# Interleaved row numbering for the routed state and the expert results in DRAM, and pacing of the row gathers ahead of the expert jobs

A Trainium2 kernel in Tile, reviewed for correctness before it was run.

## The reference

~~~python
import numpy as np
import jax
import jax.numpy as jnp
def _softmax(x, axis=-1):
    return jax.nn.softmax(x, axis=axis)
def _gelu(x):
    return jax.nn.gelu(x, approximate=True)
def _silu(x):
    return jax.nn.silu(x)
def _sigmoid(x):
    return jax.nn.sigmoid(x)
def _layernorm(x, axis=-1, eps=1e-05):
    m = jnp.mean(x, axis=axis, keepdims=True)
    v = jnp.var(x, axis=axis, keepdims=True)
    return (x - m) / jnp.sqrt(v + eps)
def _scatter_add(tgt, idx, src, axis=0):
    return tgt.at[idx].add(src)
def _segment_sum(src, seg, n):
    return jax.ops.segment_sum(src, seg, n)
kernel_name = 'mk_sandwich_d1_jaxref_r4_2899e7'
def setup_inputs(seed: int=0):
    np.random.seed(seed)
    _w = jnp.asarray
    def _L0_attn_setup():
        import jax, jax.numpy as jnp
        import numpy as np
        B, S, DIM, HD = (64, 200, 256, 128)
        BASE = 10000.0
        def _rope(t, cos, sin):
            tr = t[..., 0::2]
            ti = t[..., 1::2]
            rr = tr * cos - ti * sin
            ri = tr * sin + ti * cos
            return jnp.stack([rr, ri], axis=-1).reshape(t.shape)
        key = jax.random.key(seed)
        ks = jax.random.split(key, 5)
        x = jax.random.normal(ks[0], (B, S, DIM), jnp.float32)
        si = DIM ** (-0.5)
        so = HD ** (-0.5)
        wq = jax.random.normal(ks[1], (HD, DIM), jnp.float32) * si
        wk = jax.random.normal(ks[2], (HD, DIM), jnp.float32) * si
        wv = jax.random.normal(ks[3], (HD, DIM), jnp.float32) * si
        wo = jax.random.normal(ks[4], (DIM, HD), jnp.float32) * so
        return {'x': x, 'wq': wq, 'wk': wk, 'wv': wv, 'wo': wo}
    _L0_attn_in = _L0_attn_setup()
    def _L0_ffn_setup():
        import jax, jax.numpy as jnp
        import numpy as np
        EPS = 1e-09
        RMS_EPS = 1e-06
        TOP_K = 2
        LOOPS = 2
        def _rmsnorm(x, w):
            var = jnp.mean(x * x, axis=-1, keepdims=True)
            return x * jax.lax.rsqrt(var + RMS_EPS) * w
        def _swiglu(x, w1, w3, w2):
            h = jax.nn.silu(x @ w1) * (x @ w3)
            return h @ w2
        key = jax.random.key(seed)
        ks = jax.random.split(key, 5)
        B, S, D, F, E = (4, 512, 256, 512, 8)
        z = jax.random.normal(ks[0], (B, S, D), dtype=jnp.float32)
        norm_w = jnp.ones((D,), dtype=jnp.float32)
        router_w = jax.random.normal(ks[1], (D, E), dtype=jnp.float32) * 0.02
        w1 = jax.random.normal(ks[2], (E, D, F), dtype=jnp.float32) * 0.02
        w3 = jax.random.normal(ks[3], (E, D, F), dtype=jnp.float32) * 0.02
        w2 = jax.random.normal(ks[4], (E, F, D), dtype=jnp.float32) * 0.02
        return {'z': z, 'norm_w': norm_w, 'router_w': router_w, 'w1': w1, 'w3': w3, 'w2': w2}
    _L0_ffn_in = _L0_ffn_setup()
    _d = {'L0_attn_x': _L0_attn_in['x'], 'L0_attn_wq': _L0_attn_in['wq'], 'L0_attn_wk': _L0_attn_in['wk'], 'L0_attn_wv': _L0_attn_in['wv'], 'L0_attn_wo': _L0_attn_in['wo'], 'L0_ffn_norm_w': _L0_ffn_in['norm_w'], 'L0_ffn_router_w': _L0_ffn_in['router_w'], 'L0_ffn_w1': _L0_ffn_in['w1'], 'L0_ffn_w3': _L0_ffn_in['w3'], 'L0_ffn_w2': _L0_ffn_in['w2']}
    _x0 = _d['L0_attn_x']
    _d['L0_attn_x'] = jax.random.normal(jax.random.fold_in(jax.random.key(seed), 1), (2, 2048, 256), dtype=_x0.dtype)
    del _x0
    return _d
def reference(L0_attn_x, L0_attn_wq, L0_attn_wk, L0_attn_wv, L0_attn_wo, L0_ffn_norm_w, L0_ffn_router_w, L0_ffn_w1, L0_ffn_w3, L0_ffn_w2):
    def _L0_attn_ref(x, wq, wk, wv, wo):
        import jax, jax.numpy as jnp
        import numpy as np
        B, S, DIM, HD = (64, 200, 256, 128)
        BASE = 10000.0
        def _rope(t, cos, sin):
            tr = t[..., 0::2]
            ti = t[..., 1::2]
            rr = tr * cos - ti * sin
            ri = tr * sin + ti * cos
            return jnp.stack([rr, ri], axis=-1).reshape(t.shape)
        hd = wq.shape[0]
        seq = x.shape[1]
        q = jnp.einsum('bsd,hd->bsh', x, wq)
        k = jnp.einsum('bsd,hd->bsh', x, wk)
        v = jnp.einsum('bsd,hd->bsh', x, wv)
        inv_freq = 1.0 / BASE ** (jnp.arange(0, hd, 2, dtype=jnp.float32) / hd)
        t = jnp.arange(seq - 1, dtype=jnp.float32)
        ang = t[:, None] * inv_freq[None, :]
        cos, sin = (jnp.cos(ang), jnp.sin(ang))
        apply_rope = lambda z: jnp.concatenate([z[:, :1], _rope(z[:, 1:], cos, sin)], axis=1)
        q = apply_rope(q)
        k = apply_rope(k)
        scale = float(np.sqrt(hd))
        w = jax.nn.softmax(jnp.einsum('bqh,bkh->bqk', q, k) / scale, axis=-1)
        out = jnp.einsum('bqk,bkh->bqh', w, v)
        return jnp.einsum('bsh,dh->bsd', out, wo)
    def _L0_ffn_ref(z, norm_w, router_w, w1, w3, w2):
        import jax, jax.numpy as jnp
        import numpy as np
        EPS = 1e-09
        RMS_EPS = 1e-06
        TOP_K = 2
        LOOPS = 2
        def _rmsnorm(x, w):
            var = jnp.mean(x * x, axis=-1, keepdims=True)
            return x * jax.lax.rsqrt(var + RMS_EPS) * w
        def _swiglu(x, w1, w3, w2):
            h = jax.nn.silu(x @ w1) * (x @ w3)
            return h @ w2
        B, S, D = z.shape
        E = router_w.shape[-1]
        T = B * S
        for _ in range(LOOPS):
            z_norm = _rmsnorm(z, norm_w)
            logits = z_norm @ router_w
            scores = jax.nn.softmax(logits, axis=-1)
            topk_vals, topk_idx = jax.lax.top_k(scores, TOP_K)
            topk_vals = topk_vals / (jnp.sum(topk_vals, axis=-1, keepdims=True) + EPS)
            cw = jnp.sum(jax.nn.one_hot(topk_idx, E, dtype=z.dtype) * topk_vals[..., None], axis=-2)
            flat_z = z_norm.reshape(T, D)
            flat_cw = cw.reshape(T, E)
            mixed = jnp.zeros((T, D), dtype=z.dtype)
            for e in range(E):
                mixed = mixed + flat_cw[:, e:e + 1] * _swiglu(flat_z, w1[e], w3[e], w2[e])
            z = z + mixed.reshape(B, S, D)
        return z
    x = L0_attn_x
    x = x + _layernorm(_L0_attn_ref(_layernorm(x, axis=-1), L0_attn_wq, L0_attn_wk, L0_attn_wv, L0_attn_wo), axis=-1)
    x = x + _layernorm(_L0_ffn_ref(_layernorm(x, axis=-1), L0_ffn_norm_w, L0_ffn_router_w, L0_ffn_w1, L0_ffn_w3, L0_ffn_w2), axis=-1)
    return x
_drawn_inputs = setup_inputs
def setup_inputs(seed=0):
    import zlib
    import numpy as np
    out = dict(_drawn_inputs(seed))
    spreads = {'L0_ffn_norm_w': (1.0, 0.6)}
    factors = {'L0_ffn_router_w': 4.253, 'L0_ffn_w1': 3.705, 'L0_ffn_w3': 3.655, 'L0_ffn_w2': 3.656}
    for name, (base, spread) in spreads.items():
        noise = np.random.default_rng([zlib.crc32(name.encode()), seed]).standard_normal(out[name].shape)
        drawn = base * np.exp(spread * noise) if base else spread * noise
        out[name] = jnp.asarray(drawn.astype(out[name].dtype))
    for name, factor in factors.items():
        out[name] = (out[name] * factor).astype(out[name].dtype)
    return out
~~~

## The kernel before

This version deadlocked:

~~~text
DeadlockException: Deadlock detected!
Tile xg_8203 (needed by I-8206, InstDMACopy from kernel.py::762) is waiting for a slot of tag 'xg' (without tag= or offset=, a tile's tag is its name) of pool 'rows' (bufs=2); all of that tag's slots are held by xg_8089, xg_8145.
If the tiles on a line above must be live at the same time, raise bufs= for their tag or give some of them another tag.
  line 1362, in kernel: with tile.TileContext(nc) as tc:
~~~

Parts that the change does not touch are left out, as marked.

~~~python
import itertools
import math
from contextlib import ExitStack
import concourse.bass as bass
import concourse.tile as tile
from concourse import mybir
from concourse._compat import with_exitstack
from concourse.masks import make_identity
F32 = mybir.dt.float32
I32 = mybir.dt.int32
BF16 = mybir.dt.bfloat16
AF = mybir.ActivationFunctionType
ALU = mybir.AluOpType
AX = mybir.AxisListType
PSUM = bass.MemoryType.PSUM
DRAM = bass.MemoryType.DRAM
P = 128
G = 4
LN_EPS = 1e-5
RMS_EPS = 1e-6
TOPK_EPS = 1e-9
LOOPS = 2
TOP_K = 2
# ... lines 24 to 40 left out
):
    nc = tc.nc
    ctx.enter_context(tc.manual_schedule())
    B, S, D = x.shape
    HD = wq.shape[0]
    E, _, F = w1.shape
    ND = D // P
    NF = F // P
    TB = G * P
    NT = S // P
    NBS = S // TB
    NB = B * NBS
    SCALE = 1.0 / math.sqrt(HD)
    T = B * NT
    NX = TOP_K * T + E - 1
    SPLIT = NT + 2
    GROUPS = ((0, SPLIT), (SPLIT, T))
    NM = max(t1 - t0 for t0, t1 in GROUPS)
    FULL = TOP_K * SPLIT
    WHOLE = FULL - (E - 1)
    Z = D + E
    WE = 2 * ND * F + NF * Z
    R = D + 1
# ... lines 64 to 68 left out
    const = ctx.enter_context(tc.tile_pool(name="const", bufs=1, **left))
    wpool = ctx.enter_context(tc.tile_pool(name="experts", bufs=1, **left))
    small = ctx.enter_context(tc.tile_pool(name="small", bufs=4, **left))
    dram = ctx.enter_context(tc.tile_pool(name="scratch", bufs=1, space=DRAM))
    bigs = [ctx.enter_context(ExitStack()) for _ in range(B)]
    x1d = [
        dram.tile([P, 2, D], F32, name=f"x1d{i}", tag=f"x1d{i}") for i in range(T // 2)
    ]
    given = [
        dram.tile([(NX + 2 * T) * P, Z if l < LOOPS - 1 else D], F32, name=f"given{l}", tag=f"given{l}")
        for l in range(LOOPS)
    ]
    zd = [dram.tile([T * P, R], F32, name=f"zd{l}", tag=f"zd{l}") for l in range(LOOPS)]
    def zrows(l, i):
        return zd[l][2 * i * P : 2 * (i + 1) * P, :].rearrange("(t p) d -> p t d", p=P)
    ident = const.tile([P, P], F32, name="ident")
    make_identity(nc, ident)
    neg_half = const.tile([P, NM], F32, name="neg_half")
    nc.gpsimd.memset(neg_half, -0.5)
    ones = const.tile([P, max(P, E * NM)], F32, name="ones")
    nc.gpsimd.memset(ones, 1.0)
    before = const.tile([P, P], F32, name="before")
    order = const.tile([P, E, NM], F32, name="order")
    steps = const.tile([P, E, NM], F32, name="steps")
    tiles_i = const.tile([P, NX, E], F32, name="tiles_i")
    index = const.tile([P, E], F32, name="index")
    spare = const.tile([P, NX], F32, name="spare")
    first_row = const.tile([P, NX], F32, name="first_row")
    column = const.tile([P, P], F32, name="column")
    low = const.tile([P, 1], F32, name="low")
    high = const.tile([P, TOP_K, T], F32, name="high")
    def constants():
        nc.gpsimd.affine_select(
            out=before,
            in_=ones[:, :P],
            pattern=[[1, P]],
            compare_op=ALU.is_gt,
            fill=0.0,
# ... lines 107 to 109 left out
        for e in range(E):
            nc.gpsimd.memset(order[:, e, :], float(E - e))
            nc.gpsimd.memset(index[:, e : e + 1], float(e))
        for t in range(NM):
            nc.gpsimd.memset(steps[:, :, t], float(t * P))
        for i in range(NX):
            nc.gpsimd.memset(tiles_i[:, i, :], float(i))
        def numbers(dst, **what):
            n = dst.shape[1]
            i = yw.rearrange("p t e -> p (t e)")[:, :n].bitcast(I32)
            nc.gpsimd.iota(i, **what)
            nc.vector.tensor_copy(dst, i)
        numbers(spare, pattern=[[P, NX]], base=0, channel_multiplier=1)
        numbers(first_row, pattern=[[P, NX]], base=0, channel_multiplier=0)
        numbers(column, pattern=[[1, P]], base=0, channel_multiplier=0)
        numbers(low, pattern=[[1, 1]], base=1, channel_multiplier=1)
        numbers(
            high.rearrange("p k t -> p (k t)"),
            pattern=[[1, TOP_K * T]],
            base=0,
            channel_multiplier=0,
        )
    csum = const.tile([P, E], F32, name="csum")
    woT = const.tile([P, D + E], F32, name="woT")
    mvs = const.tile([P, 3, T, 2], F32, name="mvs")
    rds = const.tile([P, 4, T], F32, name="rds")
    gains = const.tile([P, LOOPS, TOP_K, T], F32, name="gains")
    yw = const.tile([P, T, E], F32, name="yw")
    xw = const.tile([P, T, E], F32, name="xw")
    raw = yw
    wr = const.tile([P, ND, E], F32, name="wr")
    nwp = const.tile([P, ND, 1], F32, name="nwp")
    wall = wpool.tile([P, E, WE], F32, name="wall")
    def rsqrt(dst, src, eps):
        n = dst.shape[1]
        v = small.tile([P, G], F32, tag="rs_v", name="rs_v")
        nc.vector.tensor_scalar_add(v[:, :n], src, eps)
        nc.gpsimd.tensor_tensor(dst, v[:, :n], neg_half[:, :n], ALU.pow)
    def ln_stats(src, n, kept=None):
        st = small.tile([P, G, 6], F32, tag="ln_st", name="ln_st")
        if kept is None:
            mv = small.tile([P, G, 2], F32, tag="ln_mv", name="ln_mv")
            rstd = small.tile([P, G], F32, tag="ln_rstd", name="ln_rstd")
        else:
            k, t0 = kept
            mv = mvs[:, k, t0 : t0 + n, :]
            rstd = rds[:, k, t0 : t0 + n]
        for t in range(n):
            nc.vector.bn_stats(st[:, t, :], src[:, t, :])
            nc.vector.bn_aggr(mv[:, t, :], st[:, t, :])
        rsqrt(rstd[:, :n], mv[:, :n, 1], LN_EPS)
        return mv, rstd
    def ln_bias(mv, rstd, n):
        nb = small.tile([P, G], F32, tag="ln_nb", name="ln_nb")
        nc.vector.scalar_tensor_tensor(
            nb[:, :n], mv[:, :n, 0], -1.0, rstd[:, :n], ALU.mult, ALU.mult
        )
        return nb
    def ln_apply(dst, src, mv, rstd, t):
        nc.vector.tensor_scalar(
            dst, src, mv[:, t, 0:1], rstd[:, t : t + 1], ALU.subtract, ALU.mult
        )
    def spread(dst, src, n):
        w = 32 * n
        for b in range(4):
            nc.sync.dma_start(
                out=dst[32 * b : 32 * (b + 1)],
                in_=src[w * b : w * (b + 1)].rearrange("(c q) f -> q c f", q=32),
            )
    def load_expert(e):
# ... lines 180 to 183 left out
    def scale_expert(e):
        a = ND * F
        w = wall[:, e, : 2 * a].rearrange("p (j c f) -> p j c f", j=2, c=ND)
        for c in range(ND):
            nc.gpsimd.tensor_scalar_mul(w[:, :, c, :], w[:, :, c, :], nwp[:, c, :])
            yield
    def load_blocks(dst, rows, i, n, engines=(nc.sync,) * 4):
        w = D // 4
        return [
            engines[b].dma_start(
                out=dst[32 * b : 32 * (b + 1), :].rearrange("t (a d) -> t a d", d=w),
# ... lines 195 to 199 left out
        ]
    def turn_blocks(dst, src):
        n = dst.shape[1]
        nc.vector.transpose(
            out=dst.rearrange("p c (a t) -> p a c t", t=32),
            in_=src.rearrange("p (a c d) -> p a c d", a=4, c=n),
        )
    SLOT, HALF = 12, 6
    sent = [[] for _ in range(LOOPS)]
    def keep_state(l, i, src):
        j = nc.sync.dma_start(out=zrows(l, i), in_=src)
        if 2 * i >= SPLIT:
            tc.declare_no_dep(j.ins, group=f"early{l}", reason="rows of the first group")
            tc.add_to_no_dep_group(f"late{l}", j.ins)
    class Turn:
        def __init__(self, loop, g, other=None):
            self.loop, self.g, self.other = loop, g, other
            self.t0, t1 = GROUPS[g]
            self.n = t1 - self.t0
            self.ts = slice(self.t0, t1)
            self.token = self.to = None
            self.lo, self.hi = (0, FULL + E - 1) if g == 0 else (WHOLE, NX)
        def rows_(self, l):
            self.z = fp.tile([P, NM, Z], F32, tag="z", name="z", bufs=1)[:, : self.n, :]
            self.loaded, self.of_loop = 0, l
        def load(self):
            i = self.loaded
            if 2 * i < self.n:
                nc.sync.dma_start(
                    out=self.z[:, 2 * i : 2 * i + 2, :D],
                    in_=zrows(self.of_loop, self.t0 // 2 + i)[:, :, :D],
                )
                self.loaded += 1
        def load_given(self, loop, i, engine, y=None):
            w = given[loop].shape[1]
            if y is None:
                y = fp.tile([P, 4, Z], F32, tag="given", name="given", bufs=3)[:, :, :w]
            src = given[loop][NX * P :, :].rearrange("(k n t p) d -> n p k t d", k=2, t=2, p=P)
            j = engine.dma_start(
                out=y.rearrange("p (k t) d -> p k t d", k=2), in_=src[self.t0 // 2 + i]
            )
            tc.declare_no_dep(
                j.ins,
# ... lines 243 to 246 left out
            tc.add_to_no_dep_group(f"taken{loop}", j.ins)
            return y
        def gain(self, loop, i, k, t):
            t += self.t0 + 2 * i
            return gains[:, loop, k, t : t + 1]
        def add_first(self, loop, i, y):
            w = y.shape[2]
            for t in range(2):
                z = self.z[:, 2 * i + t, :w]
                nc.scalar.mul(y[:, 2 + t, :], y[:, 2 + t, :], self.gain(loop, i, 1, t))
                nc.vector.scalar_tensor_tensor(
                    z, y[:, t, :], self.gain(loop, i, 0, t), z, ALU.mult, ALU.add
                )
        def add_second(self, i, y):
            z = self.z[:, 2 * i : 2 * i + 2, : y.shape[2]]
            nc.gpsimd.tensor_tensor(z, z, y[:, 2:, :], ALU.add)
        def first_logits(self):
            n, ts = self.n, self.ts
            full = [P, n, E]
            def col(a):
                return a.rearrange("p (t o) -> p t o", o=1).to_broadcast(full)
            def one(tag):
                return rpool.tile([P, NM], F32, tag=tag, name=tag)[:, :n]
            def by_token(tag):
                t = rpool.tile([P, E, NM], F32, tag=tag, name=tag)
                return t.rearrange("p e t -> p (e t)")[:, : n * E].rearrange(
                    "p (t e) -> p t e", e=E
                )
            mx, my, m1 = (mvs[:, k, ts, 0] for k in range(3))
            rx, ry, r1, rms = (rds[:, k, ts] for k in range(4))
            sd, sh = one("fl_sd"), one("fl_sh")
            acc, tmp = by_token("cum"), by_token("pos")
            nc.vector.scalar_tensor_tensor(
                sd, mvs[:, 0, ts, 1], LN_EPS, rx, ALU.add, ALU.mult
            )
            nc.vector.tensor_mul(sh, my, ry)
            nc.vector.tensor_tensor(sh, mx, sh, ALU.subtract)
            nc.vector.tensor_tensor(sh, sh, m1, ALU.subtract)
            yield 3
            nc.vector.tensor_tensor(acc, xw[:, ts, :], col(sd), ALU.mult)
            nc.vector.tensor_tensor(tmp, yw[:, ts, :], col(ry), ALU.mult)
            yield 3
            nc.vector.tensor_add(acc, acc, tmp)
            nc.vector.tensor_tensor(
                tmp, csum.rearrange("p (o e) -> p o e", o=1).to_broadcast(full), col(sh), ALU.mult
            )
            yield 3
            nc.vector.tensor_add(acc, acc, tmp)
            nc.vector.tensor_tensor(raw[:, ts, :], acc, col(r1), ALU.mult)
            yield 3
            nc.vector.tensor_tensor(
                self.lg.rearrange("p e t -> p t e"), raw[:, ts, :], col(rms), ALU.mult
            )
            yield 2
        def logits(self):
# ... lines 302 to 310 left out
            ms = rpool.tile([P, NM], F32, tag="fl_sd", name="ms")[:, :n]
            rms = rpool.tile([P, NM], F32, tag="fl_sh", name="rms")[:, :n]
            lg = self.lg.rearrange("p e t -> p t e")
            done, part, store = 0, None, []
            for i in range(n // 2 + 5 + 3):
                if store:
                    j = store.pop(0)
                    keep_state(self.loop, self.t0 // 2 + j, self.z[:, 2 * j : 2 * j + 2, :R])
                if part is not None:
                    w = part.stop - part.start
                    nc.vector.tensor_tensor(
                        lg[:, part, :],
                        self.z[:, part, D:Z],
                        rms[:, part].rearrange("p (t o) -> p t o", o=1).to_broadcast([P, w, E]),
                        ALU.mult,
                    )
                    nc.vector.tensor_copy(self.z[:, part, D], rms[:, part])
# ... lines 328 to 337 left out
                if 0 <= i - 2 < n // 2:
                    for t in range(2 * i - 4, 2 * i - 2):
                        sq = rpool.tile([P, D], F32, tag="sq", name="sq")
# ... lines 341 to 351 left out
        def tile_(self, tag):
            return rpool.tile([P, E, NM], F32, tag=tag, name=tag)[:, :, : self.n]
        def first_of_largest(self, s, tag):
            full = [P, E, self.n]
            m = rpool.tile([P, 1, NM], F32, tag=f"{tag}_m", name=f"{tag}_m")[:, :, : self.n]
            km = rpool.tile([P, 1, NM], F32, tag="km", name="km")[:, :, : self.n]
# ... lines 358 to 366 left out
        def route(self, pool, tag):
# ... lines 368 to 371 left out
            m = rpool.tile([P, 1, NM], F32, tag="lgm", name="lgm")[:, :, :n]
# ... lines 373 to 384 left out
            ch = rpool.tile([P, E * NM], F32, tag="ch", name="ch")[:, : E * n]
            nc.vector.tensor_add(ch.rearrange("p (e t) -> p e t", e=E), oh1, oh2)
            den = rpool.tile([P, 1, NM], F32, tag="den", name="den")[:, :, :n]
# ... lines 388 to 396 left out
            pc = pool.tile([P, 2, E * NM], F32, tag=tag, name="pc")[:, :, : E * n]
# ... lines 398 to 400 left out
            cumf = rpool.tile([P, E * NM], F32, tag="cum", name="cum")[:, : E * n]
# ... lines 402 to 405 left out
            posf = rpool.tile([P, E * NM], F32, tag="pos", name="pos")[:, : E * n]
# ... lines 407 to 410 left out
            def small_(tag):
                return rpool.tile([P, E, 1], F32, tag=tag, name=tag)
# ... lines 413 to 473 left out
            both = [
                rpool.tile([P, TOP_K, NM], t, tag=tag, name=tag)[:, :, :n]
# ... lines 476 to 488 left out
        def tables(self):
            w = self.hi - self.lo
            where = tiles_i[:, self.lo : self.hi, :]
            def row(tag):
                return rpool.tile([P, NX - WHOLE + 1], F32, tag=tag, name=tag)[:, :w]
            past = rpool.tile([P, NX - WHOLE + 1, E], F32, tag="past", name="past")[:, :w]
# ... lines 495 to 503 left out
            if self.g == 0:
                self.count = which = count
            else:
                ge = row("ge")
                nc.vector.tensor_scalar(
                    which, where[:, :, 0], self.other.shared[:, 0, :], None, ALU.subtract
                )
                nc.vector.tensor_single_scalar(ge, which, float(E), ALU.is_ge)
                nc.vector.tensor_tensor(count, count, which, ALU.subtract)
                nc.vector.tensor_mul(count, count, ge)
                yield
                nc.vector.tensor_single_scalar(ge, which, 0.0, ALU.is_ge)
                nc.vector.tensor_add(which, which, count)
                b = self.other.hi - WHOLE
# ... lines 518 to 522 left out
            clip = row("clip")
            nc.vector.tensor_scalar_min(clip, which, float(E - 1))
            self.expert = rpool.tile([P, w], I32, tag=f"expert{self.g}", name="expert")
            nc.vector.tensor_copy(self.expert, clip)
            yield
        def lists(self, pool, tag):
            n, w, C = self.n, self.hi - self.lo, 3
            tables = self.tables()
            wide = NX - WHOLE + 1
            tiles = first_row[:, self.lo : self.hi]
            self.acc = rpool.tile([P, 2, wide], F32, tag=f"list{self.g}", name="list")[:, :, :w]
            made = None
            for t in range(0, n + C, C):
                if made is not None:
                    rows, numbers, c = made
                    ps = pool.tile([P, 2, wide], F32, tag=tag, name="ps_l")[:, :, :w]
                    pairs = [(k, j) for k in range(TOP_K) for j in range(c)]
                    for k, j in pairs:
                        nc.tensor.matmul(
# ... lines 542 to 547 left out
                    if t == C:
                        nc.vector.tensor_copy(self.acc, ps)
                    else:
                        nc.vector.tensor_add(self.acc, self.acc, ps)
                    made = None
                c = min(C, n - t)
                if c > 0:
                    rows = rpool.tile([P, TOP_K, C, P], BF16, tag="rows", name="rows", bufs=2)
                    numbers = rpool.tile(
                        [P, TOP_K, C, 2, wide], BF16, tag="numbers", name="numbers", bufs=2
                    )[:, :, :, :, :w]
                    def spread_(a, size):
                        return (
                            a[:, :, t : t + c]
                            .rearrange("p k (t o) -> p k t o", o=1)
                            .to_broadcast([P, TOP_K, c, size])
                        )
                    def same(a):
                        return a.rearrange("p (k t s) -> p k t s", k=1, t=1).to_broadcast(
                            [P, TOP_K, c, a.shape[1]]
                        )
                    nc.vector.tensor_tensor(
# ... lines 570 to 573 left out
                    nc.vector.tensor_tensor(
                        two, one, spread_(high[:, :, self.ts], w), ALU.mult
                    )
                    nc.vector.tensor_scalar_mul(one, one, low)
# ... lines 578 to 582 left out
            if self.g == 0:
                acc = self.acc[:, :, :WHOLE]
            else:
                acc = self.acc
                b = self.other.hi - WHOLE
                nc.vector.tensor_add(acc[:, :, :b], acc[:, :, :b], self.other.acc[:, :, WHOLE:])
            m = acc.shape[2]
            def row(tag, kind=F32):
                return rpool.tile([P, NX - WHOLE], kind, tag=tag, name=tag)[:, :m]
            number, more, some = row("number"), row("more"), row("some")
            nc.vector.scalar_tensor_tensor(
                number, acc[:, 1, :], float(P), acc[:, 0, :], ALU.mult, ALU.add
            )
            nc.vector.tensor_scalar(
                more, acc[:, 1, :], float(T), -float(T * P), ALU.is_ge, ALU.mult
            )
            nc.vector.tensor_add(more, more, number)
            nc.vector.tensor_scalar(more, more, -1.0, 0.0, ALU.add, ALU.max)
            self.token = row(f"token{self.g}", I32)
            nc.vector.tensor_copy(self.token, more)
            yield 4
            nc.vector.tensor_single_scalar(some, acc[:, 0, :], 0.0, ALU.is_gt)
            nc.vector.scalar_tensor_tensor(
                number, number, float(NX * P - 1), some, ALU.add, ALU.mult
            )
            nc.vector.tensor_tensor(
                number, number, spare[:, self.lo : self.lo + m], ALU.max
            )
            self.to = row(f"to{self.g}", I32)
            nc.vector.tensor_copy(self.to, number)
            yield 4
        def before(self, pool, tag):
            self.lg = rpool.tile([P, E, NM], F32, tag="lg", name="lg")[:, :, : self.n]
            if self.loop == 0:
                yield from self.first_logits()
            else:
                yield from self.logits()
            yield from self.route(pool, tag)
            yield from self.lists(pool, tag)
        def out_(self, i, z, x1, mv, rstd):
            nb = ln_bias(mv, rstd, 2)
            to = self.z[:, 2 * i : 2 * i + 2, :D]
            for t in range(2):
                nc.scalar.activation(
                    to[:, t, :],
                    z[:, t, :],
                    AF.Identity,
# ... lines 630 to 632 left out
            yield
            nc.vector.tensor_tensor(to, to, x1, ALU.add)
            yield
            nc.sync.dma_start(out=ob[self.t0 // 2 + i], in_=to)
            yield
        def load_x1(self, i, x1=None):
            if x1 is None:
                x1 = fp.tile([P, 2, D], F32, tag="x1", name="x1", bufs=3)
            nc.sync.dma_start(out=x1, in_=x1d[self.t0 // 2 + i])
            return x1
        def fetch(self):
            self.rows_(self.loop)
# ... lines 645 to 647 left out
        def finish(self):
            n = self.n // 2
            y, x1, ends = {}, {}, []
            for h in range(2 * n + 8):
# ... lines 652 to 654 left out
                i, odd = divmod(h - 5, 2)
                if not odd and 0 <= i < n:
                    z = self.z[:, 2 * i : 2 * i + 2, :D]
                    ends.append(self.out_(i, z, x1.pop(i), *ln_stats(z, 2)))
                i, odd = divmod(h - 3, 2)
                if not odd and 0 <= i < n:
                    self.add_second(i, y.pop(i))
                i, odd = divmod(h - 2, 2)
                if not odd and 0 <= i < n:
                    self.add_first(self.loop, i, y[i])
                    x1[i] = self.load_x1(i)
                i, odd = divmod(h, 2)
                if not odd and i < n:
                    y[i] = self.load_given(self.loop, i, nc.sync)
                yield 8
            assert not ends
        def ready(self):
            yield from self.fetch()
            self.x1 = []
            for i in range(self.n // 2):
                if i < 3:
                    x1 = None
                elif i < 6:
                    x1 = spool.tile([P, 2, D], F32, tag="xb", name="x1_b", bufs=3)
                else:
                    x1 = spool.tile([P, 2, R], F32, tag="xg", name="x1_g", bufs=2)[:, :, :D]
                self.x1.append(self.load_x1(i, x1))
                yield HALF
        def last(self):
# ... lines 684 to 686 left out
            def diagonal(i):
                d = fp.tile([P, 4, P], F32, tag="g", name="diagonal", bufs=3)
                for k in range(2):
                    for t in range(2):
                        nc.gpsimd.tensor_scalar_mul(
                            d[:, 2 * k + t, :], ident, self.gain(self.loop, i, k, t)
                        )
                diagonals[i] = d
            def state(i):
                pool, tag = ((ps_h, "p1"), (ps_h, "p3"), (ps_r, "r"))[i % 3]
                sums[i] = pool.tile([P, 2, D], F32, tag=tag, name="sum")
# ... lines 698 to 708 left out
            for i in range(n):
                if i < 3:
                    b = None
                elif i < 6:
                    b = fp.tile([P, 4, D], F32, tag="gb", name="given_b", bufs=3)
                else:
                    b = fp.tile([P, 4, D], F32, tag="given", name="given", bufs=3)
# ... lines 716 to 743 left out
    A = ND * F
    AHEAD = 3
    GATHER = 6
    LAG = 5
    class Job:
# ... lines 749 to 755 left out
        def gather(self):
            k = self.i % 2
            if k == 0:
                self.xg = spool.tile([P, 2, R], F32, tag="xg", name="xg", bufs=2)
# ... lines 760 to 767 left out
            nc.gpsimd.memset(small.tile([1, 1], F32, tag="gap", name="gap"), 0.0)
# ... lines 769 to 771 left out
        def keep(self, other):
            n = 1 if other is None else 2
            self.xs = dram.tile([2 * P, R], F32, tag="xs", name="xs", bufs=4)
# ... lines 775 to 777 left out
        def load(self, other):
            n = 1 if other is None else 2
            xb = spool.tile([P, 2, D], F32, tag="xb", name="xb", bufs=3)
            rms = spool.tile([P, 2, 1], F32, tag="rms", name="rms", bufs=6)
# ... lines 782 to 785 left out
        def turned(self):
            self.xT = fp.tile([P, ND, P], F32, tag="xT", name="xT", bufs=3)
            turn_blocks(self.xT, self.xb)
        def hidden(self):
# ... lines 790 to 792 left out
            p1 = ps_h.tile([P, F], F32, tag="p1", name="p1")
            p3 = ps_h.tile([P, F], F32, tag="p3", name="p3")
# ... lines 795 to 804 left out
            self.a = fp.tile([P, F], F32, tag="a", name="a")
            nc.scalar.activation(self.a, p1, AF.Silu, scale=self.rms)
            self.p3 = p3
        def gate(self):
            g = fp.tile([P, F], F32, tag="g", name="g", bufs=3)
            nc.vector.tensor_tensor(g, self.a, self.p3, ALU.mult)
            if self.second is None:
                gd = self.first.gd
            else:
                gd = self.gd = dram.tile([2 * P, F], F32, tag="gd", name="gd", bufs=5)
            nc.sync.dma_start(out=gd[:P] if self.second is not None else gd[P:], in_=g)
        def hidden_back(self):
            gb = fp.tile([P, 2, F], F32, tag="gb", name="gb", bufs=3)
# ... lines 818 to 824 left out
        def turn_hidden(self):
            self.gT = fp.tile([P, NF, P], F32, tag="gT", name="gT", bufs=2)
            turn_blocks(self.gT, self.gb)
        def mix(self):
            py = ps_y.tile([P, Z], F32, tag="y", name="py")
            w = Z if self.loop < LOOPS - 1 else D
            for f in range(NF):
                o = 2 * A + f * Z
# ... lines 833 to 840 left out
        def give(self):
            w = self.py.shape[1]
            y = fp.tile([P, Z], F32, tag="y", name="y", bufs=4)[:, :w]
            nc.scalar.mul(y, self.py, self.rms)
            i = nc.gpsimd.indirect_dma_start(
                out=given[self.loop],
                out_offset=bass.IndirectOffsetOnAxis(ap=self.row(self.turn.to), axis=0),
                in_=y,
                in_offset=None,
            )
            nc.gpsimd.memset(small.tile([1, 1], F32, tag="gap", name="gap"), 0.0)
# ... lines 852 to 854 left out
            sent[self.loop].append(i)
    jobs = [Job(l, i) for l in range(LOOPS) for i in range(NX)]
    NJ = len(jobs)
    for m in range(0, NJ, 2):
        jobs[m].second, jobs[m + 1].first = jobs[m + 1], jobs[m]
    for m in range(1, NJ):
        jobs[m].before = jobs[m - 1]
    gathered = kept = loaded = 0
    def pair(m):
        return (jobs[m], jobs[m + 1]) if jobs[m].i + 1 < NX else (jobs[m], None)
    def fetch_rows(m, rest=()):
        nonlocal gathered, kept, loaded
        def load():
            nonlocal loaded
            if loaded < kept:
                one, other = pair(loaded)
                one.load(other)
                loaded += 1 if other is None else 2
        def keep():
            nonlocal kept
            one, other = pair(kept)
            n = 1 if other is None else 2
            if gathered >= kept + n:
                one.keep(other)
                kept += n
        def gather():
            nonlocal gathered
            if jobs[gathered].turn.to is not None:
                jobs[gathered].gather()
                gathered += 1
        if loaded <= min(m + AHEAD, NJ - 1):
            load()
        if kept <= min(m + AHEAD + 1, NJ - 1):
            keep()
        for _ in range(2):
            if gathered <= min(m + GATHER, NJ - 1):
                gather()
        if loaded <= min(m + 2, NJ - 1):
            while jobs[loaded].turn.to is None or jobs[min(loaded + 1, NJ - 1)].turn.to is None:
                next(rest)
            while loaded <= min(m + 2, NJ - 1):
                gather()
                keep()
                load()
    loaded = 0
    hold = [
        bigs[b].enter_context(tc.tile_pool(name=f"seq{b}", bufs=1, **(left if b else right)))
# ... lines 902 to 905 left out
    with tc.tile_pool(name="proj1", bufs=1, **left) as p1, tc.tile_pool(
        name="proj", bufs=2, **left
    ) as pp, tc.tile_pool(name="proj_t", bufs=3, space=PSUM) as ps_t, tc.tile_pool(
        name="proj_m", bufs=4, space=PSUM
    ) as ps_m:
        warm = p1.tile([P, 1], F32, name="warm")
        nc.scalar.activation(warm, neg_half[:, :1], AF.Exp)
        wqkvT = p1.tile([P, ND, 3 * HD + E], F32, name="wqkvT")
        wn = pp.tile([P, 3, D], F32, tag="qk", name="wn")
# ... lines 915 to 917 left out
        def load_x(n):
            if n < NB:
                t = pp.tile([P, G, D], F32, tag="x", name="x", bufs=3)
# ... lines 921 to 923 left out
        rwn = p1.tile([P, ND, E], F32, name="rwn")
        nwc = p1.tile([P, ND, 1], F32, name="nwc")
# ... lines 926 to 928 left out
        won = p1.tile([P, ND, HD], F32, name="won")
        nc.scalar.dma_start(out=won, in_=wo.rearrange("(c p) h -> p c h", p=P))
        cs = p1.tile([P, NT, HD // 2], F32, name="cs")
        sn = p1.tile([P, NT, HD // 2], F32, name="sn")
# ... lines 933 to 937 left out
        with nc.allow_non_contiguous_dma("norm_w by partitions"):
            spread(nwp, norm_w.rearrange("(d o) -> d o", o=1), ND)
        held = {}
        def stats(n, t):
            ti = n * G + t
            st = small.tile([P, G, 6], F32, tag="ln_st", name="ln_st")
            nc.vector.bn_stats(st[:, t, :], xs[n][:, t, :])
            nc.vector.bn_aggr(mvs[:, 0, ti, :], st[:, t, :])
            if t == G - 1:
                mv = mvs[:, 0, n * G : (n + 1) * G, :]
                rstd = rds[:, 0, n * G : (n + 1) * G]
                rsqrt(rstd, mv[:, :, 1], LN_EPS)
                held[n, "nb"] = rstd, ln_bias(mv, rstd, G)
        def apply(n):
            rstd, nb = held.pop((n, "nb"))
            h = pp.tile([P, G, D], F32, tag="h", name="h", bufs=1)
            for t in range(G):
# ... lines 955 to 960 left out
                )
            held[n, "h"] = h
        def turn_h(n):
            h = held.pop((n, "h"))
            hT = pp.tile([P, ND, TB], F32, tag="hT", name="hT")
            for c in range(ND):
                tp = ps_t.tile([P, G, P], F32, tag="tp", name="tp_h")
                for t in range(G):
                    nc.tensor.transpose(tp[:, t, :], h[:, t, c * P : (c + 1) * P], ident)
                nc.scalar.copy(hT[:, c, :].rearrange("p (t s) -> p t s", t=G), tp)
            held[n, "hT"] = hT
        def project(n, t):
            b, g = divmod(n, NBS)
            if t == 0:
                if g == 0:
                    qkT.append(hold[b].tile([P, 2, S], F32, tag="qkT", name="qkT"))
                    vn.append(hold[b].tile([P, NT, HD + E], F32, tag="v", name="v"))
                held[n, "qk"] = pp.tile([P, G, 2, HD], F32, tag="qk", name="qk")
            hT, qk = held[n, "hT"], held[n, "qk"]
            ti = g * G + t
            pm = ps_m.tile([P, 3 * HD + E], F32, tag="pm", name="pm")
# ... lines 982 to 990 left out
            tc_ = pp.tile([P, 2, HD // 2, 2], F32, tag="rc", name="rc")
            ts_ = pp.tile([P, 2, HD // 2, 2], F32, tag="rs", name="rs")
# ... lines 993 to 1007 left out
        def turn_qk(n):
            b, g = divmod(n, NBS)
            qk = held.pop((n, "qk"))
            for j in range(2):
                tp = ps_t.tile([P, G, P], F32, tag="tp", name="tp_qk")
# ... lines 1013 to 1020 left out
        for c in range(ND):
            tp = ps_t.tile([P, 3, P], F32, tag="tp", name="tp_w")
# ... lines 1023 to 1030 left out
        for n in range(NB):
# ... lines 1032 to 1042 left out
            if n == 0:
                tp = ps_t.tile([P, ND, P], F32, tag="tp", name="tp_wo")
# ... lines 1045 to 1047 left out
                tp = ps_t.tile([P, 2, E], F32, tag="tp", name="tp_wr")
# ... lines 1049 to 1061 left out
    KC = 512
    NKC = S // KC
    QG = 2
    NP = B * NT // QG
    ROUTED = SPLIT // QG
    NS = NT // 2
    LEAD = NS + 1
    with tc.tile_pool(name="prob", bufs=9, **left) as pprob, tc.tile_pool(
        name="probT", bufs=4, **left
    ) as ppt, tc.tile_pool(name="att", bufs=2, **left) as pa, tc.tile_pool(
        name="att_s", bufs=NKC + 1, space=PSUM
    ) as ps_s, tc.tile_pool(name="att_t", bufs=2, space=PSUM) as ps_t, tc.tile_pool(
        name="att_o", bufs=1, space=PSUM
    ) as ps_o:
        sc, nms, s4s, prs, pts, pos, ys = {}, {}, {}, {}, {}, {}, {}
        pw = bigs[0].enter_context(tc.tile_pool(name="turned", bufs=1, **right))
        def extend(e):
            wb = pw.tile([P, NF, D], F32, tag="wb", name="wb")
            load_blocks(wb.rearrange("p a d -> p (a d)"), w2[e], 0, NF)
            yield
            wT = pw.tile([P, ND, NF, 4, 32], F32, tag="wT", name="wT")
# ... lines 1083 to 1088 left out
            ps = ps_t.tile([P, NF, E], F32, tag="tp", name="tp_e")
# ... lines 1090 to 1104 left out
        def score(u):
            t, c = divmod(u, NKC)
            b, qi = divmod(t, NT)
            if c == 0:
                nms[t] = small.tile([P, NKC], F32, tag="m4", name="m4")
            sc[u] = ps_s.tile([P, KC], F32, tag="sc", name="sc")
# ... lines 1111 to 1118 left out
            if c == NKC - 1:
                nm = small.tile([P, 1], F32, tag="nm", name="nm")
# ... lines 1121 to 1123 left out
        def exponents(u):
            t, c = divmod(u, NKC)
            if c == 0:
                s4s[t] = small.tile([P, NKC], F32, tag="s4", name="s4", bufs=6)
            prs[u] = pprob.tile([P, KC], F32, tag="pr", name="pr")
# ... lines 1129 to 1136 left out
        def transposes(p, g):
            tp = ps_t.tile([P, 2, QG, P], F32, tag="tp", name="tp_p")
# ... lines 1139 to 1143 left out
            pts[p, g] = ppt.tile([P, 2, QG * P], F32, tag="pt", name="pt")
# ... lines 1145 to 1149 left out
        def values(p, g):
            if g == 0:
                pos[p] = ps_o.tile([P, QG * P], F32, tag="po", name="po")
# ... lines 1153 to 1161 left out
        def leave(p):
            q0 = p * QG
            late = p == NP - 1
            oT = (
                rpool.tile([P, QG * P], F32, tag="sq", name="oT_l")
                if late
                else pa.tile([P, QG * P], F32, tag="oT", name="oT", bufs=1)
            )
            nc.scalar.copy(oT, pos.pop(p))
            rs = small.tile([P, QG], F32, tag="rsum", name="rsum")
# ... lines 1172 to 1175 left out
            if late:
                xr = fp.tile([P, QG, D], F32, tag="x1", name="xr_l", bufs=3)
                y = fp.tile([P, 4, Z], F32, tag="given", name="y_l", bufs=3)[:, :QG, :]
            else:
                xr = pa.tile([P, QG, D], F32, tag="xr", name="xr", bufs=1)
                y = pa.tile([P, QG, Z], F32, tag="y", name="y")
            nc.sync.dma_start(out=xr, in_=x2[p])
            for i in range(QG):
                py = (
                    ps_r.tile([P, Z], F32, tag="r", name="py_l")
                    if late
                    else ps_o.tile([P, Z], F32, tag="po", name="py")
# ... lines 1188 to 1203 left out
            st = small.tile([P, QG, 6], F32, tag="ln_st", name="ln_st")
# ... lines 1205 to 1208 left out
            two = small.tile([P, 2, QG], F32, tag="two", name="two")
# ... lines 1210 to 1223 left out
        WHEN = {3: (0, 1), 4: (2, 3), 5: (4,), 6: (5,), 7: (6,)}
# ... lines 1225 to 1229 left out
        for u in range(NS * NP + LEAD + 1):
# ... lines 1231 to 1251 left out
            if a == 0 and 0 < p <= NP:
# ... lines 1253 to 1255 left out
                if p == NP // B:
                    bigs[0].close()
                    rpool = ctx.enter_context(tc.tile_pool(name="route", bufs=1, **right))
                    spool = ctx.enter_context(tc.tile_pool(name="rows", bufs=2, **right))
# ... lines 1260 to 1276 left out
    fp = ctx.enter_context(tc.tile_pool(name="ffn", bufs=2, **right))
    ps_h = ctx.enter_context(tc.tile_pool(name="ffn_h", bufs=2, space=PSUM))
    ps_y = ctx.enter_context(tc.tile_pool(name="ffn_y", bufs=2, space=PSUM))
    ps_r = ctx.enter_context(tc.tile_pool(name="ffn_r", bufs=2, space=PSUM))
# ... lines 1281 to 1334 left out
_INS = [
# ... lines 1336 to 1346 left out
def kernel(**inputs):
# ... lines 1348 to 1354 left out
    args = [
        nc.dram_tensor(name, a.shape, mybir.dt.from_np(a.dtype), kind="ExternalInput").ap()
        for name, a in arrays.items()
    ]
    args.append(
        nc.dram_tensor("out_0", inputs["L0_attn_x"].shape, F32, kind="ExternalOutput").ap()
# ... lines 1361 to 1366 left out
~~~

## The change

The two top-k copies of each token-tile pair are numbered side by side, so that `load_given` reads one block of 4·P consecutive rows with a plain access pattern. The state rows `zd` use the same numbering with gaps, so a token's state row is its result row with the top-k bit masked off by a single `bitwise_and`. The look-ahead gather now starts a new `xg` tile only while fewer than two gathered pairs are waiting to be loaded, which is meant to remove the slot deadlock of the previous version.

~~~diff
--- before.py
+++ after.py
@@ -77,11 +77,11 @@
     given = [
         dram.tile([(NX + 2 * T) * P, Z if l < LOOPS - 1 else D], F32, name=f"given{l}", tag=f"given{l}")
         for l in range(LOOPS)
     ]
-    zd = [dram.tile([T * P, R], F32, name=f"zd{l}", tag=f"zd{l}") for l in range(LOOPS)]
+    zd = [dram.tile([2 * T * P, R], F32, name=f"zd{l}", tag=f"zd{l}") for l in range(LOOPS)]
     def zrows(l, i):
-        return zd[l][2 * i * P : 2 * (i + 1) * P, :].rearrange("(t p) d -> p t d", p=P)
+        return zd[l][4 * i * P : (4 * i + 2) * P, :].rearrange("(t p) d -> p t d", p=P)
     ident = const.tile([P, P], F32, name="ident")
     make_identity(nc, ident)
     neg_half = const.tile([P, NM], F32, name="neg_half")
     nc.gpsimd.memset(neg_half, -0.5)
@@ -116,17 +116,23 @@
             nc.gpsimd.memset(tiles_i[:, i, :], float(i))
         def numbers(dst, **what):
             n = dst.shape[1]
             i = yw.rearrange("p t e -> p (t e)")[:, :n].bitcast(I32)
-            nc.gpsimd.iota(i, **what)
+            k = [n for _, n in what["pattern"]]
+            if len(k) == 3:
+                nc.gpsimd.iota(
+                    i.rearrange("p (a b c) -> p a b c", b=k[1], c=k[2]), **what
+                )
+            else:
+                nc.gpsimd.iota(i, **what)
             nc.vector.tensor_copy(dst, i)
         numbers(spare, pattern=[[P, NX]], base=0, channel_multiplier=1)
         numbers(first_row, pattern=[[P, NX]], base=0, channel_multiplier=0)
         numbers(column, pattern=[[1, P]], base=0, channel_multiplier=0)
         numbers(low, pattern=[[1, 1]], base=1, channel_multiplier=1)
         numbers(
             high.rearrange("p k t -> p (k t)"),
-            pattern=[[1, TOP_K * T]],
+            pattern=[[2, TOP_K], [4, T // 2], [1, 2]],
             base=0,
             channel_multiplier=0,
         )
     csum = const.tile([P, E], F32, name="csum")
@@ -233,11 +239,11 @@
         def load_given(self, loop, i, engine, y=None):
             w = given[loop].shape[1]
             if y is None:
                 y = fp.tile([P, 4, Z], F32, tag="given", name="given", bufs=3)[:, :, :w]
-            src = given[loop][NX * P :, :].rearrange("(k n t p) d -> n p k t d", k=2, t=2, p=P)
+            r = NX * P + 4 * P * (self.t0 // 2 + i)
             j = engine.dma_start(
-                out=y.rearrange("p (k t) d -> p k t d", k=2), in_=src[self.t0 // 2 + i]
+                out=y, in_=given[loop][r : r + 4 * P, :].rearrange("(a p) d -> p a d", p=P)
             )
             tc.declare_no_dep(
                 j.ins,
                 group=f"sent{loop}",
@@ -592,15 +598,14 @@
             number, more, some = row("number"), row("more"), row("some")
             nc.vector.scalar_tensor_tensor(
                 number, acc[:, 1, :], float(P), acc[:, 0, :], ALU.mult, ALU.add
             )
-            nc.vector.tensor_scalar(
-                more, acc[:, 1, :], float(T), -float(T * P), ALU.is_ge, ALU.mult
-            )
-            nc.vector.tensor_add(more, more, number)
-            nc.vector.tensor_scalar(more, more, -1.0, 0.0, ALU.add, ALU.max)
+            nc.vector.tensor_scalar(more, number, -1.0, 0.0, ALU.add, ALU.max)
             self.token = row(f"token{self.g}", I32)
             nc.vector.tensor_copy(self.token, more)
+            nc.vector.tensor_single_scalar(
+                self.token, self.token, 2 * T * P - 1 - 2 * P, ALU.bitwise_and
+            )
             yield 4
             nc.vector.tensor_single_scalar(some, acc[:, 0, :], 0.0, ALU.is_gt)
             nc.vector.scalar_tensor_tensor(
                 number, number, float(NX * P - 1), some, ALU.add, ALU.mult
@@ -878,9 +883,10 @@
                 one.keep(other)
                 kept += n
         def gather():
             nonlocal gathered
-            if jobs[gathered].turn.to is not None:
+            held = sum(jobs[i].i % 2 == 0 for i in range(loaded, gathered))
+            if jobs[gathered].turn.to is not None and (jobs[gathered].i % 2 or held < 2):
                 jobs[gathered].gather()
                 gathered += 1
         if loaded <= min(m + AHEAD, NJ - 1):
             load()
~~~

## The check

The check is the build for the chip, then a run in the instruction-level simulator with its race detector on. The run must end, and the outputs must be finite and agree with the reference within bounds. The ways it can end:

A. it passes
B. a data race: two accesses to the same memory (SBUF, PSUM or DRAM) that nothing orders, a PSUM bank conflict among them
C. a semaphore race: a wait that different increments can meet, or an increment or clear that is not ordered with a wait and can change what the wait sees
D. deadlock or hang: instructions wait on each other for ever, whether the build finds the cycle, the simulator stops, or the run times out
E. NaN or inf turns up in an output or on the way
F. wrong values: finite, but they differ from the reference by more than the check allows
G. a read of memory that was never written or still holds another tile's data, or an access out of bounds
H. the build refuses the kernel: no space, an operand or instruction that the hardware rules do not allow, or a check of the builder such as low-precision accumulation
I. the chip stops the program with an error

## The review, before the run

Sizes: T=32, P=128, NX=71, SPLIT=18, WHOLE=29, NJ=142.

**Slots of `xg` (bufs=2), the earlier deadlock.** A pair takes a slot at its even job's gather. Its readers end at `keep` or, at the latest visible point, at `load`. The gate counts even jobs in `range(loaded, gathered)`. Since `kept >= loaded`, it is safe for either release point: a third tile starts only after one of the two held pairs is loaded.

Traces of `fetch_rows`:
- Cold start, if calls run from m=0 in order and routing is ready. In that count, at m=2, gathered=8 and loaded=4, with pairs 4 and 6 held. The forced loop's `gather()` is refused, `keep()` raises kept to 8, and `load()` raises loaded to 6. At m=3 the load precedes the next gather.
- Steady state, at the trips where a new pair is gathered: loaded=m+4, kept=m+6, gathered=m+7. A new pair sees one held pair and passes, so the gate costs nothing.
- Loop edge, with singleton job 70, if routing is ready: xg70 at m=64, xg71 at m=65 after pair 68 is loaded, xg73 at m=67 after 70 is loaded. There are never three.
- Turn edge at jobs 99/100, if routing is not ready until it is forced at m=97: 101 and 102 are gathered at m=98, 103 and 104 at m=99. Job 105 is refused until loads happen, and by m=101 the steady state is back.

**Can the forced `while` spin?** When the gate refuses, `gathered` is on an even job and the first held pair is complete. `keep()` or `load()` therefore advances.

**Index past `jobs`.** `gather()` and `keep()` in that loop are unguarded, but at m=135 loaded is 139, so `loaded <= min(m + 2, NJ - 1)` is false to the end.

**`xb` (3), `rms` (6).** Load times do not move in these traces. In them the peaks are pairs 68, 70, 71 for `xb` and 62 to 71 for `rms`, which fit.

**`x1_g` on tag `xg`.** It is created after three `x1_b` tiles fill tag `xb`. It can only work after the last load, and the gate does not delay that.

**Numbering.** The iota `[[2,2],[4,16],[1,2]]` over (k, t//2, t%2) gives 4·(t//2)+2k+t%2, at most 63, which is exact in BF16. The split view `b=16, c=2` of 64 columns leaves a=2. The comprehension's `n` does not leak.

**Result rows.** `number-1` is high·128+p, so `to` is NX·P+high·P+p. `load_given` reads rows from NX·P+4P·i, with block a=2k+t. That matches `y[:, t]` and `y[:, 2+t]` in `add_first`. The last row read ends at (71+64)·P, the exact size of `given`.

**State rows.** Bit 8 is k. The mask is 8191−256=7935, so the token is (4i+b)·128+p. `zrows` writes 4i·P to (4i+2)·P with the same order. Padding gives −1, is clamped to 0, and masks to 0, a row written in the first group. The gaps in `zd` are never written, and no token points there.

**Integer step.** `self.token` is I32 in and out and the scalar is a Python int. The Trainium skill's page on DVE scalar operands says logical operations work on raw bits with a raw 32-bit immediate, so the AND is exact.

**Ordering in DRAM.** Group 0 now owns rows 0 to 36P and group 1 rows 36P to 64P, in both `zd` and the result area. The `early` and `late` exemptions still name disjoint groups, because SPLIT is even. The gather and scatter dependencies are not touched. The visible `give` has no bounds argument tied to T·P, and the gather call's length suggests the same form.

**PSUM, engines, numerics.** No bank, matmul or rounding changes. Replacing the old `more` subtraction by the mask removes one vector operation and no information.

**Least trust.** The pacing in `fetch_rows` deserves the least trust. The driver's calls are not shown, and the old build stopped at its first blocked tile, so a later shortage would be new. If `xg` were read after `load`, two slots would again be too few. The visible `rms` and `xb` tiles argue against that.

Chances: A 0.69, B 0.05, C 0.01, D 0.12, E 0.01, F 0.05, G 0.02, H 0.04, I 0.01.

Forecast: A.

## The result

The version passed the check.

## Why

**The slots of `xg`.** This is the place where the earlier version stopped, so it decides most.

By their numbers, `xg_8089` and `xg_8145` were made first and `xg_8203` after them. The message puts the waiting DMA at `kernel.py::762`, inside `Job.gather`. So the third tile's first write waits for a slot, and the reads that would free the two older tiles most likely stand later in the code.

The new line `held = sum(jobs[i].i % 2 == 0 for i in range(loaded, gathered))` with `held < 2` refuses a third tile until one of the two older pairs has passed `load`. Freeing at `keep` happens no later than that, so both release points that the review names are covered.

The old code can be put through the same count, if calls run from m=0 in order and routing is ready. After m=1, `loaded` and `kept` are 4 and `gathered` is 6. At m=2, `kept` becomes 6 and `gathered` 8. The forced loop then calls `gather()` for job 8 before `load()`.

Tiles of jobs 4 and 6 are not yet loaded, so a third tile is needed if a tile lives until `load`. If a tile were freed at `keep`, job 4's slot would already be free there. The printed deadlock therefore suits release at `load` better. The reading code and the driver's calls are left out, so the trip that stopped is not proved. The numbers in the message do not favour m=2: the tiles lie 56 and 58 apart, while in this count only two `gather` calls stand between the tiles of jobs 6 and 8, and between those of jobs 4 and 6 there are also a `keep` and whatever the driver issues between calls. A later trip that catches up in the same way is possible.

With the gate, the same m=2 call skips job 8, `keep` raises `kept` to 8 and `load` raises `loaded` to 6. At m=3 a load comes before the next gather. A slip that would break this is counting from `kept` instead of `loaded`: it would allow the third tile if release waits for `load`. Not run.

**The forced loop ends.** When the gate refuses, two complete pairs are held, so either `keep()` or `load()` moves. Each such refusal is followed by progress in the same trip.

**The numbering.** Three places must agree:
- `pattern=[[2, TOP_K], [4, T // 2], [1, 2]]` gives tile number 4·(t//2)+2k+t%2.
- `load_given` starts at `NX * P + 4 * P * (self.t0 // 2 + i)` and takes four blocks in the order (k, t).
- `zrows` takes rows `4 * i * P : (4 * i + 2) * P`, the k=0 half.

Had the old pattern stayed, rows would have been scattered to k·T+t and read elsewhere, which gives wrong or unwritten data. Not run.

**The mask.** `2 * T * P - 1 - 2 * P` is 7935, all 13 bits but the one worth 256, which is k. Without it every k=1 token would point into the gaps of `zd`, which nothing writes. Padding is clamped to 0 first and stays 0. The whole check passed, so the integer AND did what was needed in the simulator.

**Order in DRAM.** Group 0 owns rows below 36·P and group 1 those above, in `zd` and in the result area, because SPLIT=18 is even. An exemption that rests on the two groups having disjoint rows therefore still holds; what the `sent` and `taken` exemptions rest on is in lines left out. The race detector reported nothing.

**Not settled.** No run shown takes the two parts of the change apart. The pass shows they hold together. It does not show whether the gate alone would have been enough, nor when `xg` is freed.

## On a chip

The pass does not show chip timing, and the pairs exempted by `declare_no_dep` in `keep_state` rest on disjoint rows by construction, as the code's numbering gives them. What separates or orders the pairs exempted in `load_given` is in lines left out. The exact integer AND agrees with what the Trainium skill's page on DVE scalar operands states about raw-bit mode. Nothing shown ran this kernel on a chip.

## The review in hindsight

The forecast was right. The deciding step was the count of pairs in `range(loaded, gathered)`. It was carried through the cold start, the steady state, the loop edge and the turn edge at jobs 99/100 (the one at jobs 28/29 was not traced), together with the argument that the forced loop always advances. Matching the iota, `load_given`, `zrows` and the mask with numbers closed the wrong-values case.

One real gap: the review left the release point open, "at `keep` or, at the latest visible point, at `load`", and did not put the old code through the same count. That count needs a third tile at m=2 only if release waits for `load`. It would have shown a trip at which the old code can run out of slots and the gate does not, though not that the printed deadlock arose there, and could have lowered the 0.12 given to another deadlock.

The remark on `x1_g` said when it is created and that it must come after the last load, but not how many such tiles are made. Had `ready` been called for a group of 18 tiles, it would have asked for three such tiles. For the 14-tile group it asks for one. The call is in lines left out.

## What to carry to other kernels

When a look-ahead fetch deadlocks over slots, gate it on the last event that can free a slot, then count the warm-up trips and the edges as well as the steady state. Run the failing version through the same count, since it can show which release point the failure suits. When rows are renumbered, write the formula at the index maker, the writer and each reader, and check that masked or padded indices land on rows that are written before they are read.
